# A change to a kernel

A Trainium2 kernel in Tile. Each change is traced through the code before it is run; then its result is given, and at the end why.

## The inputs

From the reference program:

~~~python
kernel_name = 'mk_adj_resnorm_d4_adj_256_0c1270'
~~~

The reference program's inputs, by name, type and shape:

~~~text
x: float32 [128, 128, 256]
adj: float32 [128, 128]
L0_gnn_W_lin: float32 [256, 256]
L0_gnn_W_val: float32 [256, 256]
L0_gnn_a: float32 [4, 64]
L0_gnn_W_out: float32 [256, 256]
L0_gnn_src: int32 [512]
L0_gnn_dst: int32 [512]
L1_gnn_W1: float32 [256, 512]
L1_gnn_W2: float32 [512, 1024]
L1_gnn_W3: float32 [1024, 256]
L2_gnn_W: float32 [3, 256, 256]
L2_gnn_bias: float32 [256]
L3_gnn_W1: float32 [512, 256]
L3_gnn_b1: float32 [512]
L3_gnn_g1: float32 [512]
L3_gnn_be1: float32 [512]
L3_gnn_W2: float32 [256, 512]
L3_gnn_b2: float32 [256]
L3_gnn_g2: float32 [256]
L3_gnn_be2: float32 [256]
~~~

## The kernel

This version passes the check below. Parts that the changes do not touch are left out, as marked.

~~~python
from contextlib import ExitStack
import concourse.bass as bass
import concourse.tile as tile
from concourse import mybir
from concourse.masks import make_identity
from concourse._compat import with_exitstack
F32 = mybir.dt.float32
I32 = mybir.dt.int32
BF16 = mybir.dt.bfloat16
AF = mybir.ActivationFunctionType
ALU = mybir.AluOpType
AX = mybir.AxisListType
PSUM = bass.MemoryType.PSUM
DRAM = bass.MemoryType.DRAM
SLOPE = 0.2
LOG_EPS = 1e-8
# ... lines 17 to 22 stand in the diff
    nc = tc.nc
    B, N, D = x.shape
    H, DH = a.shape
    E = src.shape[0]
    P = 128
    assert N == P and D == 2 * P and E == 4 * P and H * DH == D and DH == 64
    NE = E // P
    DC = D // P
    QB = 4
    NQ = B // QB
    R = QB * H
    F1, F2 = w1.shape[1], w2.shape[1]
    K1, K2 = F1 // P, F2 // P
# ... lines 36 to 40 left out
    def ctile(shape, name, dtype=F32, pool=const):
        return pool.tile(shape, dtype, tag=name, name=name)
    def ps(name):
        return psum.tile([P, 512], F32, tag="ps", name=name)
# ... lines 45 to 47 left out
    att_dram = [ctile([N * N + E, R], f"attd{q}", pool=dram) for q in range(2)]
    ident = ctile([P, P], "ident")
    make_identity(nc, ident)
    eps = ctile([P, 1], "eps")
    nc.vector.memset(eps, EPS)
    ones = ctile([P, P], "ones")
    nc.vector.memset(ones, 1.0)
# ... lines 55 to 62 left out
    def batch_norm(stats, c, vecs, scale, shift, slot):
# ... lines 64 to 67 left out
        nc.vector.tensor_scalar(t[:, 3:4], t[:, 0:1], b, b, op0=ALU.add, op1=ALU.subtract)
        nc.vector.reciprocal(t[:, 2:3], t[:, 2:3])
# ... lines 70 to 85 left out
    def norm_apply(pool, r, mv, sd):
        n = r.shape[1]
        rs = pool.tile([P, n], F32, tag="ln_rs", name="ln_rs", bufs=3)
        nc.vector.reciprocal(rs, sd)
# ... lines 90 to 95 left out
    with ExitStack() as phase:
        cst = phase.enter_context(tc.tile_pool(name="cst", bufs=1))
        class Quad:
            pe = None
        class Seven:
            def __init__(self, mm, part, out):
                self.mm, self.part, self.out = mm, part, out
            def p1(self):
                self.y = ps("y")
                self.mm(self.y, "A11", "B11", True)
                self.k1 = self.part(self.y, 0)
            def p5(self):
                self.z = ps("z")
                self.mm(self.z, "S1", "T1", True)
            def p2(self):
                x = ps("x")
                self.mm(x, "A12", "B21", True)
                self.out(0, 0, x, self.k1)
            def p6(self):
                self.mm(self.y, "S2", "T2", False)
                self.k2 = self.part(self.y, 1)
            def p7(self):
                self.mm(self.y, "S3", "T3", False)
                self.k3 = self.part(self.y, 2)
                self.out(1, 1, self.z, self.k3)
            def p4(self):
                self.mm(self.y, "A22", "T4", False)
                self.out(1, 0, self.y, None)
            def p3(self):
                self.mm(self.z, "S4", "B22", False)
                self.out(0, 1, self.z, self.k2)
# ... lines 127 to 137 left out
        quads = [Quad() for _ in range(NQ)]
        def cload(shape, name, ap, eng=None, dtype=F32, pool=cst):
# ... lines 140 to 142 left out
        ws = phase.enter_context(tc.tile_pool(name="ws", bufs=2))
        wk = phase.enter_context(tc.tile_pool(name="wk", bufs=2))
        def load_x(q, tag="xr", bufs=3, pool=wk):
            t = pool.tile([P, QB, D], F32, tag=tag, name=f"{tag}{q}", bufs=bufs)
            nc.sync.dma_start(t, x[q * QB:(q + 1) * QB].rearrange("b n d -> n b d"))
            return t
        quads[0].xr = load_x(0)
        wqv = cload([P, DC, 2 * D], "wqv", w_qv_t.rearrange("(c p) f -> p c f", p=P))
        a_sb = cload([P, N], "adj", adj)
        a_bc = ctile([P, D], "a_bc", pool=cst)
        wt_t = ctile([P, N], "wt_t", pool=cst)
        split_t = ctile([P, 2, N], "split_t", pool=cst)
        diag_bc = ctile([P, N], "diag_bc", pool=cst)
        ahat_t = ctile([P, N], "ahat_t", pool=cst)
        src_idx = ctile([P, NE], "src_idx", I32, cst)
        dst_idx = ctile([P, NE], "dst_idx", I32, cst)
        att_idx = ctile([P, NE], "att_idx", I32, cst)
        log_col = ctile([P, NE], "log_col", pool=cst)
        keep_f = ctile([R, E], "keep_f", BF16, cst)
# ... lines 162 to 167 stand in the diff
            copy = copy or nc.vector.tensor_copy
            s = quads[k]
            s.xts = []
            for j in range(0, QB, 2):
                pt = ps("pt").rearrange("p (b c n) -> p b c n", b=2, c=DC)
                for t in range(2):
                    for c in range(DC):
                        nc.tensor.transpose(pt[:, t, c, :], xg[:, j + t, c * P:(c + 1) * P], ident)
                xt = temp("xt").rearrange("p (b c n) -> p b c n", b=2, c=DC)
                copy(xt, pt)
                s.xts.append(xt)
        def values(k, i, copy=None, qt=None, xv=None):
            copy = copy or nc.vector.tensor_copy
            s = quads[k]
            if i == 0:
                s.qt = wk.tile([P, QB, D], F32, tag="xb", name=f"qt{k}", bufs=1) if qt is None else qt
                s.xv = ws.tile([P, QB, D], F32, tag="xv", name=f"xv{k}", bufs=3) if xv is None else xv
            pq = ps("pq")
            for c in range(DC):
                nc.tensor.matmul(pq, s.xts[i // 2][:, i % 2, c, :], wqv[:, c, :], start=(c == 0), stop=(c == DC - 1))
            nc.scalar.copy(s.qt[:, i, :], pq[:, :D])
            copy(s.xv[:, i, :], pq[:, D:])
            if i == QB - 1 and k > 0:
                spill(k)
# ... lines 192 to 195 left out
        def weight_blocks(w, t):
            b = {f"B{c + 1}{h + 1}": w[:, c, h * 256:(h + 1) * 256] for c in range(2) for h in range(2)}
            b.update(T1=b["B12"], T2=t[:, 0], T3=t[:, 1], T4=t[:, 2])
            sums_b(b, b)
            return b
# ... lines 201 to 215 left out
        def queries(k, room):
            s = quads[k]
            s.qt = wk.tile([P, QB, D], F32, tag="xb", name=f"qt{k}", bufs=1)
            s.xv = ws.tile([P, QB, D], F32, tag="xv", name=f"xv{k}", bufs=3)
            a = node_blocks(s.xts, room)
            def part(bank, i):
                nc.scalar.copy(room[2 + i], bank)
                return room[2 + i]
            def out(row, col, bank, kept_):
                to = (s.qt, s.xv)[col][:, 2 * row:2 * row + 2, :].rearrange("p b d -> p (b d)")
                if kept_ is None:
                    nc.scalar.copy(to, bank)
                else:
                    nc.vector.tensor_add(to, bank, kept_)
            return Seven(node_product(a, queries.blocks), part, out)
        def gather(k):
            quads[k].z = {c: z_buffer(k, c) for c in range(NE - 1)}
            for t in range(2):
                for c in range(NE - 1):
                    gather_one(k, t, c)
        def z_buffer(k, c):
            return ws.tile([P, QB * D], F32, tag="zs", name=f"zs{k}_{c}", bufs=NE - 1)
        def gather_one(k, t, c):
            s = quads[k]
            idx, op = ((src_idx, ALU.bypass), (dst_idx, ALU.add))[t]
# ... lines 241 to 249 stand in the diff
            for c in range(NE):
                pz = ps("pz")
                nc.tensor.matmul(pz, onehot[:, c * P:(c + 1) * P], s.qt[:, 2 * h:2 * h + 2, :], start=True, stop=True)
                nc.scalar.copy(s.z[c][:, h * 512:(h + 1) * 512], pz)
        def sorted_scores(k, perm, chunks=range(NE)):
            s = quads[k]
            if 0 in chunks:
                s.pe = ps("pe")
            for c in chunks:
                nc.tensor.matmul(s.pe[:R, :], s.es[:, c, :], perm[:, c, :], start=(c == 0), stop=(c == NE - 1))
# ... lines 260 to 266 stand in the diff
            nc.vector.tensor_mul(z3, z3, a_bc.unsqueeze(1).to_broadcast([P, QB, D]))
            nc.vector.reduce_sum(s.es[:, c, :], z.rearrange("p (r d) -> p r d", d=DH), axis=AX.X)
            if weight is not None:
                nc.vector.tensor_scalar(s.es[:, c, :], s.es[:, c, :], weight[:, c:c + 1], None, op0=ALU.add)
            elif c == NE - 1:
# ... lines 272 to 313 stand in the diff
            return wk.tile([P, R * N], F32, tag="adc", name="adc", bufs=1)
        def by_row(k, j, copy=None):
            s = quads[k]
            if j == 0:
                s.adc = adc_tile().rearrange("p (r s) -> p r s", r=R)
            (copy or nc.scalar.copy)(s.adc[:, j * H:(j + 1) * H, :],
                                     s.ad.rearrange("p (s r) -> p r s", r=R)[:, j * H:(j + 1) * H, :])
        def aggregate(k):
            s = quads[k]
            s.yts = yts = []
            for j in range(0, QB, 2):
                py = ps("py").rearrange("p (b c n) -> p b c n", b=2, c=DC)
                for t in range(2):
                    for dc in range(DC):
                        for h in range(2):
                            r0 = (j + t) * H + dc * 2 + h
                            d0 = dc * P + h * DH
                            nc.tensor.matmul(py[h * DH:(h + 1) * DH, t, dc, :], s.xv[:, j + t, d0:d0 + DH], s.adc[:, r0, :],
                                             start=True, stop=True, tile_position=(0, h * DH))
                yt = temp("yt").rearrange("p (b c n) -> p b c n", b=2, c=DC)
                nc.scalar.copy(yt, py)
                yts.append(yt)
        def stage_a(k):
            s = quads[k]
            yts = s.yts
            for j in range(0, QB, 2):
                po = ps("po").rearrange("p (b d) -> p b d", d=D)
                for t in range(2):
                    for dc in range(DC):
                        nc.tensor.matmul(po[:, t, :], yts[j // 2][:, t, dc, :], wo[:, dc, :],
                                         start=(dc == 0), stop=(dc == DC - 1))
                xj = s.xr[:, j:j + 2, :]
                nc.vector.tensor_add(xj, xj, po)
                layer_norm(wk, xj)
        def mix1(k, j):
            s = quads[k]
            pm = ps("pm").rearrange("p (b c n) -> p b c n", b=2, c=DC)
            for t in range(2):
                for dc in range(DC):
                    nc.tensor.matmul(pm[:, t, dc, :], s.xr[:, j + t, dc * P:(dc + 1) * P], wt_t,
                                     start=True, stop=True)
            mx = temp("mx").rearrange("p (b c n) -> p b c n", b=2, c=DC)
            nc.scalar.copy(mx, pm)
            if j == 0:
                s.mx = {}
                s.h1 = {}
                s.m2 = m2_tile().rearrange("p (t c b n) -> p t c b n", t=7, c=2, b=2)
            s.mx[j] = mx
        def first(k, i):
            s = quads[k]
            ph = ps("ph")
            for dc in range(DC):
                nc.tensor.matmul(ph, s.mx[i // 2 * 2][:, i % 2, dc, :], w1_sb[:, dc, :],
# ... lines 367 to 371 left out
        def first_seven(k):
            s = quads[k]
            room = room_of("adc", 4)
            a = node_blocks([s.mx[0], s.mx[2]], room)
            def part(bank, i):
                to = room[2 + i % 2]
                nc.scalar.copy(to, bank)
                return to
            def out(row, col, bank, kept_):
                h1 = temp("h1")
                if kept_ is not None:
                    nc.vector.tensor_add(h1, bank, kept_)
                nc.scalar.activation(h1, bank if kept_ is None else h1, AF.Relu)
                for t in range(2):
                    for c in range(2):
                        s.h1[2 * row + t, 2 * col + c] = h1[:, (2 * t + c) * P:(2 * t + c + 1) * P]
            return Seven(node_product(a, first_seven.blocks), part, out)
        B11, B21, B22, T1, T2, T3, T4 = range(7)
        def m2_tile():
            return wk.tile([P, 7 * 2 * 2 * N], F32, tag="m2", name="m2", bufs=1)
        def mix2(k, i):
            s = quads[k]
            pm = ps("pm2").rearrange("p (r c n) -> p r c n", r=2, n=N)
            for c in range(K1):
                nc.tensor.matmul(pm[:, c // 2, c % 2, :], s.h1[i, c], wt_t, start=True, stop=True)
            m2 = [s.m2[:, t, :, i % 2, :] for t in range(7)]
            if i < 2:
                nc.vector.tensor_copy(s.m2[:, B11:B21 + 1, :, i, :], pm)
                return
            nc.scalar.copy(m2[B22], pm[:, 1])
            nc.vector.tensor_sub(m2[T1], pm[:, 0], m2[B11])
            nc.vector.tensor_sub(m2[T3], m2[B22], pm[:, 0])
# ... lines 404 to 407 left out
        def second_sums():
            blocks = {"A11": w2_sb[:, :2, :512], "A12": w2_sb[:, 2:, :512], "A21": w2_sb[:, :2, 512:],
                      "A22": w2_sb[:, 2:, 512:], "S1": w2_s[:, 0], "S2": w2_s[:, 1], "S4": w2_s[:, 2]}
            blocks["S3"] = blocks["A21"]
            sums_a(blocks, blocks)
            second.blocks = blocks
        def second(k, between):
            s = quads[k]
            s.h2 = [wk.tile([P, 2, QB, N], F32, tag="h2", name=f"h2_{g}", bufs=4) for g in range(4)]
            y, z, x = [None] * 2, [None] * 2, [None] * 2
            p1, u2, u3 = [None] * 2, [None] * 2, [None] * 2
            def product(bank, g, blk_a, blk_b):
                new = bank[g] is None
                if new:
                    bank[g] = ps("ph2").rearrange("p (i b n) -> p i b n", i=2, b=2)
                wa = second.blocks[blk_a]
# ... lines 424 to 430 left out
            def keep(to, g, name):
                to[g] = temp(name).rearrange("p (i b n) -> p i b n", i=2, b=2)
                nc.scalar.copy(to[g], y[g])
# ... lines 434 to 437 left out
            def relu(g, row, col, src_=None):
                h = block(g, row, col)
                nc.scalar.activation(h, h if src_ is None else src_, AF.Relu)
            def after(i):
                for f in between.get(i, ()):
                    f()
            product(y, 0, "A11", B11)
            keep(p1, 0, "p1")
            after(0)
            product(y, 1, "A11", B11)
            keep(p1, 1, "p1")
            after(1)
            product(x, 0, "A12", B21)
            total(0, 0, 0, x, p1)
# ... lines 452 to 462 left out
            total(1, 0, 0, x, p1)
# ... lines 464 to 491 left out
        def third(k, j):
            s = quads[k]
            p3 = ps("p3")
            for t in range(2):
                for f in range(K2):
                    if f == K2 // 2:
                        yield
                    nc.tensor.matmul(p3[:, t * D:(t + 1) * D], s.h2[f // 2][:, f % 2, j + t, :], w3_sb[:, f, :],
                                     start=(f == 0), stop=(f == K2 - 1))
                if t == 0:
                    yield
            s3 = temp("s3")
            nc.scalar.copy(s3, p3)
            if j == 0:
                s.s3 = {}
            s.s3[j] = s3
        def third_mix(k, j):
            s = quads[k]
            po = ps("po1")
            nc.tensor.matmul(po, wt_t, s.s3[j], start=True, stop=True)
            xj = s.xr[:, j:j + 2, :]
            nc.vector.tensor_add(xj, xj, po.rearrange("p (b d) -> p b d", d=D))
            s.mv = norm_stats(wk, xj)
        def third_norm(k, j):
            s = quads[k]
            xj = s.xr[:, j:j + 2, :]
            norm_apply(wk, xj, s.mv, norm_root(wk, s.mv))
            if j == 0:
                s.xb = wk.tile([P, QB, D], F32, tag="xb", name=f"xb{k}", bufs=1)
            nc.gpsimd.tensor_add(s.xb[:, j:j + 2, :], xj, bias.unsqueeze(1).to_broadcast([P, 2, D]))
        def stage_e(k):
            s = quads[k]
            mss, po, pt = {}, None, None
            def mix(i):
                nonlocal pt
                ms = wk.tile([P, 3 * DC * N], F32, tag="ms", name="ms").rearrange("p (k c n) -> p k c n", k=3, c=DC)
                pm = ps("pm3").rearrange("p (c k n) -> p c k n", c=DC, k=2)
# ... lines 529 to 531 left out
                nc.scalar.copy(ms[:, 1:3].rearrange("p k c n -> p c k n"), pm)
                pt = ps("pt3")[:, :DC * N].rearrange("p (c n) -> p c n", c=DC)
                for dc in range(DC):
                    nc.tensor.transpose(pt[:, dc, :], s.xr[:, i, dc * P:(dc + 1) * P], ident)
                nc.vector.tensor_mul(ms[:, 0], pt, diag_bc.unsqueeze(1).to_broadcast([P, DC, N]))
                mss[i] = ms
            def prod(i):
                nonlocal po
                if i % 2 == 0:
                    po = ps("po2").rearrange("p (b d) -> p b d", d=D)
# ... lines 542 to 549 left out
            yield
            prod(0)
            yield
            mix(2)
            prod(1)
            yield
            mix(3)
            layer_norm(wk, s.xr[:, 0:2, :])
            prod(2)
            yield
            prod(3)
            layer_norm(wk, s.xr[:, 2:4, :])
            nc.sync.dma_start(x3_dram[k], s.xr.rearrange("p b d -> p (b d)"))
        def stage_f(k):
            s = quads[k]
            wide = [wk.tile([P, 3 * DC * N], F32, tag="ms", name="ag") for _ in range(DC)]
            ag = [w[:, :QB * N] for w in wide]
            s.spare = [w[:, QB * N:] for w in wide]
            pas = [ps("pa") for _ in range(DC)]
# ... lines 569 to 572 left out
            for dc, pa in enumerate(pas):
                nc.scalar.copy(ag[dc], pa)
            s.ag = ag
        def hidden_sums():
            blocks = {f"A{o + 1}{h + 1}": l3w1[:, h, o * 256:(o + 1) * 256] for o in range(2) for h in range(2)}
            for i in range(4):
                blocks[f"S{i + 1}"] = l3w1_s[:, i]
            sums_a(blocks, blocks)
            hidden.blocks = blocks
# ... lines 582 to 584 left out
        def hidden(k, room):
# ... lines 586 to 591 left out
            def mm(bank, i, j, new):
                for f in range(2):
                    nc.tensor.matmul(bank[:, f * half:(f + 1) * half], hidden.blocks[i][:, f * P:(f + 1) * P], b[j],
                                     start=new and f == 0, stop=f == 1, skip_group_check=True)
            def part(bank, i):
                nc.scalar.copy(room[1 + i], bank)
                return room[1 + i]
            def out(row, col, bank, kept_):
                to = zt[:, 2 * row:2 * row + 2, col * half:(col + 1) * half]
                bank = bank.rearrange("p (f n) -> p f n", f=2)
                if kept_ is None:
                    nc.scalar.copy(to, bank)
# ... lines 604 to 611 left out
        def hidden_last(k, c):
# ... lines 613 to 615 left out
            ph = ps("ph3")
# ... lines 617 to 622 left out
        cst2 = phase.enter_context(tc.tile_pool(name="cst2", bufs=1))
        wo = ctile([P, DC, D], "wo", pool=cst2)
        w1_sb = ctile([P, DC, F1], "w1", pool=cst2)
        w1_s = ctile([P, 3, F1 // 2], "w1_s", pool=cst2)
# ... lines 627 to 635 left out
        def scratch(name, dtype=F32):
            if not halves_left:
                t = wk.tile([P, 2, E], F32, tag="h2", name=name, bufs=4)
                halves_left.extend((t[:, 1], t[:, 0]))
            t = halves_left.pop()
            return t if dtype == F32 else t.bitcast(dtype)
        def run(*parts):
            for p in parts:
                p()
        def iteration(k):
            a, c, b, e, g = k - 1, k, k + 1, k + 2, k + 3
            has_c, has_b, has_e, has_g = c < NQ, b < NQ, e < NQ, g < NQ
            if has_b and b > 2:
# ... lines 649 to 655 stand in the diff
                score(e, 0)
# ... lines 657 to 664 stand in the diff
                if has_b:
                    for j, i in enumerate((1, 3, 8, 10)):
                        between[i].append(lambda j=j: by_row(b, j))
                if has_g:
                    between[11].append(lambda: values_in(g, quads[g].xg))
                second(c, between)
            if has_g and g + 1 < NQ:
# ... lines 672 to 677 stand in the diff
            if not has_c:
# ... lines 679 to 691 stand in the diff
                q.p7()
            run(h.p2, h.p6)
            next(steps, None)
# ... lines 695 to 701 stand in the diff
            run(h.p4, h.p3)
            hidden_stats(a)
            if has_g:
# ... lines 705 to 711 stand in the diff
                attention(e)
                scatter(e)
            rest = third(c, 2)
            if not has_b:
                next(rest)
                third_mix(c, 0)
                third_norm(c, 0)
                for _ in rest:
                    pass
                third_mix(c, 2)
                third_norm(c, 2)
                quads[c].layer2 = stage_e(c)
                next(quads[c].layer2)
                return
            mix1(b, 0)
            mix1(b, 2)
            third_mix(c, 0)
            next(rest)
            w = first_seven(b)
            third_norm(c, 0)
            next(rest)
            run(w.p1, w.p5, w.p2)
            next(rest)
            w.p6()
            next(rest, None)
            w.p7()
            third_mix(c, 2)
            w.p4()
            w.p3()
            third_norm(c, 2)
            quads[c].layer2 = stage_e(c)
            next(quads[c].layer2)
            for i in range(QB):
                mix2(b, i)
# ... lines 746 to 800 stand in the diff
            for t, ap in ((0, src), (1, dst)):
                nc.scalar.dma_start(cols_i[:, t, :], ap.rearrange("(c p) -> p c", p=P))
            for t, ap in ((0, src), (1, dst)):
                nc.scalar.dma_start(rows_i[t], bass.AP(tensor=ap.tensor, offset=ap.offset, ap=[[0, P], [1, E]]))
            nc.scalar.dma_start(a_bc, bass.AP(tensor=a.tensor, offset=a.offset, ap=[[0, P], [1, D]]))
            pos = scratch("pos")
            nc.gpsimd.iota(pos, pattern=[[1, E]], base=0, channel_multiplier=0,
                           allow_small_or_imprecise_dtypes=True)
            small = [wk.tile([P, NE], F32, tag=f"small{i}", name=f"small{i}", bufs=1) for i in range(8)]
            pos_col, key_col, rank, pair_col, count, again, picked, weight = small
            nc.gpsimd.iota(pos_col, pattern=[[P, NE]], base=0, channel_multiplier=1,
                           allow_small_or_imprecise_dtypes=True)
            borrowed = m2_tile()
            zero = borrowed[:, :N * R]
            nc.gpsimd.memset(zero, 0.0)
            nc.vector.memset(keep_f, 0.0)
            nc.vector.memset(keep_b, 0.0)
            ends = wk.tile([P, 4, NE], F32, tag="ends", name="ends", bufs=1)
            nc.vector.tensor_copy(ends[:, :2, :], cols_i)
            nc.vector.scalar_tensor_tensor(key_col, ends[:, 0, :], float(E), pos_col, op0=ALU.mult, op1=ALU.add)
            adj_idx = wk.tile([P, NE], I32, tag="adj_idx", name="adj_idx", bufs=1)
            nc.vector.scalar_tensor_tensor(adj_idx, ends[:, 0, :], float(N), ends[:, 1, :], op0=ALU.mult, op1=ALU.add)
            onehot = scratch("onehot")
            nc.vector.tensor_scalar(onehot, rows_i[0], pos_col[:, 0:1], None, op0=ALU.is_equal)
            nc.vector.scalar_tensor_tensor(onehot, rows_i[1], pos_col[:, 0:1], onehot, op0=ALU.is_equal, op1=ALU.add)
            key_row = scratch("key_row")
            nc.vector.scalar_tensor_tensor(key_row, rows_i[0], float(E), pos, op0=ALU.mult, op1=ALU.add)
            less = scratch("less")
            for c in range(NE):
                nc.vector.tensor_scalar(less, key_row, key_col[:, c:c + 1], 0.0, op0=ALU.is_lt, op1=ALU.add,
# ... lines 831 to 834 left out
            src_wide = wk.tile([P, NE, R], F32, tag="src_wide", name="src_wide", bufs=1)
            nc.vector.tensor_copy(src_wide, ends[:, 0, :].unsqueeze(2).to_broadcast([P, NE, R]))
# ... lines 837 to 840 left out
            quads[1].xr = load_x(1)
            nc.sync.dma_start(wo, w_out_t.rearrange("(c p) f -> p c f", p=P))
            nc.sync.dma_start(att_dram[0][:N * N, :].rearrange("(t s) r -> t (s r)", s=N), zero)
            quads[2].xr = load_x(2)
            nc.sync.dma_start(w1_sb, w1.rearrange("(c p) f -> p c f", p=P))
            nc.sync.dma_start(att_dram[1][:N * N, :].rearrange("(t s) r -> t (s r)", s=N), zero)
            quads[3].xg = load_x(3, "xg", 1, ws)
# ... lines 848 to 857 left out
            quads[0].z = {c: z_buffer(0, c) for c in range(NE - 1)}
            quads[0].z[NE - 1] = z2[:, 0, :]
            values_in(0, quads[0].xr, nc.scalar.copy)
            for h in range(2):
                for i in range(2):
                    values(0, 2 * h + i, nc.scalar.copy,
                           xv=borrowed[:, N * R:N * R + QB * D].rearrange("p (b d) -> p b d", d=D))
                ends_sum(0, h, onehot)
            pair_row = scratch("pair_row")
            nc.vector.scalar_tensor_tensor(pair_row, rows_i[1], float(N), rows_i[0], op0=ALU.mult, op1=ALU.add)
            nc.vector.scalar_tensor_tensor(pair_col, ends[:, 1, :], float(N), ends[:, 0, :], op0=ALU.mult, op1=ALU.add)
            same = scratch("same")
            for c in range(NE):
                nc.vector.tensor_scalar(same, pair_row, pair_col[:, c:c + 1], 0.0, op0=ALU.is_equal, op1=ALU.add,
# ... lines 872 to 875 left out
            nc.vector.scalar_tensor_tensor(weight, picked, LOG_EPS, count, op0=ALU.add, op1=ALU.mult)
            nc.scalar.activation(weight, weight, AF.Ln)
            nc.vector.scalar_tensor_tensor(ends[:, 3, :], again, DROP, weight, op0=ALU.mult, op1=ALU.add)
            nc.vector.scalar_tensor_tensor(weight, pos_col, float(N * N), pair_col, op0=ALU.add, op1=ALU.subtract)
            nc.vector.tensor_mul(weight, weight, again)
            nc.vector.tensor_add(ends[:, 2, :], weight, pair_col)
            pc = ps("pcol")[:, :NE * 4].rearrange("p (c t) -> p c t", t=4)
# ... lines 883 to 887 left out
            pr = ps("src_row")
            for c in range(NE):
                nc.tensor.matmul(pr[:R, :], src_wide[:, c, :], perm[:, c, :], start=(c == 0), stop=(c == NE - 1))
            src_row = scratch("src_row")
            nc.scalar.copy(src_row[:R, :], pr[:R, :])
            values_in(1, quads[1].xr, nc.scalar.copy)
            for c in range(2):
                score(0, c, ends[:, 3, :])
                values(1, 2 * c, nc.scalar.copy)
                values(1, 2 * c + 1, nc.scalar.copy)
            nc.vector.tensor_tensor(keep_f[:, 1:], src_row[:R, 1:], src_row[:R, :E - 1], op=ALU.is_equal)
            nc.vector.tensor_tensor(keep_b[:, :E - 1], src_row[:R, 1:], src_row[:R, :E - 1], op=ALU.is_equal)
            for rs, kp in ((reset_f, keep_f), (reset_b, keep_b)):
                nc.vector.tensor_scalar(rs, kp, 1.0, BIG, op0=ALU.subtract, op1=ALU.mult)
            for c in range(2, NE):
                score(0, c, ends[:, 3, :])
            sorted_scores(0, perm, range(NE - 1))
            sorted_columns((0, 1))
# ... lines 906 to 982 stand in the diff
            for k in range(1, NQ + 1):
                iteration(k)
    with ExitStack() as phase:
        bufs = phase.enter_context(tc.tile_pool(name="bufs", bufs=1))
        cst = phase.enter_context(tc.tile_pool(name="cst3", bufs=1))
        keep = phase.enter_context(tc.tile_pool(name="keep", bufs=1))
        wk = phase.enter_context(tc.tile_pool(name="wk3", bufs=2))
        st2 = ctile([P, DC, NQ, 6], "st2", pool=cst)
        NZ, NT = 8, 4
        def buf(name, tag="zbuf"):
            return bufs.tile([P, 2 * QB * N], F32, tag=tag, name=name, bufs=NZ if tag == "zbuf" else NT)
        def load_z(q):
            if q == NQ - 1:
                return [kept["z"][:, 2 * h:2 * h + 2, :] for h in range(2)]
            z = [buf(f"zl{q}_{h}").rearrange("p (c n) -> p c n", c=2) for h in range(2)]
# ... lines 998 to 1002 left out
        diag2 = ctile([P, DC, P], "diag2", pool=cst)
        shift_bc = ctile([P, D], "shift_bc", pool=cst)
        wide = ctile([P, DC, P], "wide", pool=cst)
# ... lines 1006 to 1008 left out
        def spread(o):
            nc.vector.tensor_scalar(wide[:, o, :], ident, sh2[:, o:o + 1], None, op0=ALU.mult)
            nc.vector.tensor_scalar(diag2[:, o, :], ident, sc2[:, o:o + 1], None, op0=ALU.mult)
        with tc.manual_schedule(engines=None):
            ws_ = ctile([P, 4, 2, P], "l3w2_s", pool=cst)
# ... lines 1014 to 1021 left out
            def plain(q, z, jobs, last=False):
                ag = out_tile(q)
                po = [ps("po3") for _ in range(DC)]
# ... lines 1025 to 1034 left out
            class Pair:
                pass
# ... lines 1037 to 1062 left out
            def kept_copy(d, name):
                t = bufs.tile([P, QB * N], F32, tag="part", name=name, bufs=3)
                nc.scalar.copy(t, d.y)
                return t
            def result(d, o, t, bank=None, part=None):
                ag = outs[d.q + t][:, o, :]
                if bank is None:
                    nc.scalar.copy(ag, d.y)
# ... lines 1071 to 1077 left out
            def pair(d, old, new):
                if d:
                    d.y, d.x, d.zb = ps("y3"), ps("x3p"), ps("z3")
# ... lines 1081 to 1083 left out
                    d.p1 = kept_copy(d, "p1_3")
# ... lines 1085 to 1096 left out
                if d:
# ... lines 1098 to 1103 left out
                    result(d, 0, 0, d.x, d.p1)
# ... lines 1105 to 1118 left out
            for q in range(0, NQ - 2, 2):
                if q + 2 < NQ - 2:
                    pairs.append(begin(q + 2))
# ... lines 1122 to 1124 left out
                pair(pairs[d], pairs[d - 1] if d else None, pairs[d + 1] if d + 1 < n else None)
            for c in range(K3):
                relu(z_last, c)
            pair(None, pairs[-1], None)
            plain(NQ - 2, z_last, [(o, c) for o in range(DC) for c in range(K3)], True)
            x3s, sums, mvs, coefs = {}, {}, {}, {}
# ... lines 1131 to 1134 left out
            def scaled(q):
                ag = outs[q]
                pt = [ps("pt3").rearrange("p (b d) -> p b d", d=D) for _ in range(2)]
                for o in range(DC):
                    if q > 0:
                        halves(q, o, ag)
                    for j in range(2):
                        nc.tensor.transpose(pt[0][:, j, o * P:(o + 1) * P], ag[:, o, j * N:(j + 1) * N], ident)
                if q == 0:
                    pr = ps("shift_ps")[:, :D]
                    nc.tensor.matmul(pr, ones, wide.rearrange("p o n -> p (o n)"), start=True, stop=True)
                    nc.scalar.copy(shift_bc, pr)
# ... lines 1147 to 1151 left out
                nc.tensor.matmul(pt[1], ident, x3s[q][:, 2:, :], start=False, stop=True, skip_group_check=True)
# ... lines 1153 to 1203 left out
def kernel(**inputs):
# ... lines 1205 to 1234 left out
    for name, a in given.items():
        a = _np.ascontiguousarray(a)
        arrays[f"in_{name}_dram"] = a
        args.append(nc.dram_tensor(f"in_{name}_dram", a.shape, _mybir.dt.from_np(a.dtype), kind="ExternalInput").ap())
# ... lines 1239 to 1243 left out
~~~

## The check

Each version is built for the chip and then run in the instruction-level simulator with its race detector on. The run must end, and the outputs must be finite and agree with the reference within bounds. A version can fail by a data race, a semaphore race, a deadlock, NaN or inf, wrong values, a read of memory that it has not written, or a refusal by the build. The simulator fills memory that was never written with NaN and refuses most reads of bytes that still belong to an earlier tile. Tile gives a tile its slot at its first write; tiles of one tag take their slots in the order in which the code first writes them, while other ready work may be reordered; a deadlock over slots is found when the kernel is built.

## Change 1, to the kernel above

~~~diff
--- before.py
+++ after.py
@@ -17,6 +17,7 @@
 EPS = 1e-5
 BIG = 1e38
 DROP = -1e30
+GAP = 32
 @with_exitstack
 def gnn_stack(ctx: ExitStack, tc: tile.TileContext, x, adj, w_qv_t, a, w_out_t, src, dst,
               w1, w2, w3, l2_w, l2_bias, l3_w1_t, l3_b1, l3_g1, l3_be1, l3_w2_t, l3_b2, l3_g2, l3_be2, out):
@@ -162,6 +163,10 @@
         keep_b = ctile([R, E], "keep_b", BF16, cst)
         reset_f = ctile([R, E], "reset_f", BF16, cst)
         reset_b = ctile([R, E], "reset_b", BF16, cst)
+        scores = ctile([P, NE, GAP], "scores", pool=cst)
+        pair = ctile([GAP + R, E], "pair", pool=cst)
+        nc.vector.memset(scores, 0.0)
+        nc.vector.memset(pair, 0.0)
         def temp(name):
             return wk.tile([P, 512], F32, tag="t", name=name, bufs=6)
         def values_in(k, xg, copy=None):
@@ -241,9 +246,10 @@
             nc.gpsimd.indirect_dma_start(out=s.z[c], out_offset=None, in_=s.qd,
                                          in_offset=bass.IndirectOffsetOnAxis(ap=idx[:, c:c + 1], axis=0),
                                          compute_op=op)
-        def gather_last(k):
-            quads[k].z[NE - 1] = z_buffer(k, NE - 1)
-            for t in range(2):
+        def gather_last(k, steps=range(2)):
+            if 0 in steps:
+                quads[k].z[NE - 1] = z_buffer(k, NE - 1)
+            for t in steps:
                 gather_one(k, t, NE - 1)
         def ends_sum(k, h, onehot):
             s = quads[k]
@@ -260,7 +266,7 @@
         def score(k, c, weight=None):
             s = quads[k]
             if c == 0:
-                s.es = ws.tile([P, NE, R], F32, tag="es", name=f"es{k}", bufs=1)
+                s.es = scores[:, :, :R]
             z = s.z[c]
             nc.vector.scalar_tensor_tensor(z, z, SLOPE, z, op0=ALU.mult, op1=ALU.max)
             z3 = z.rearrange("p (b d) -> p b d", d=D)
@@ -272,42 +278,45 @@
                 nc.vector.tensor_add(s.es, s.es, log_col.unsqueeze(2).to_broadcast([P, NE, R]))
         def softmax_parts(k):
             s = quads[k]
-            pe = s.pe
-            if pe is None:
-                pe = ps("pe")
+            f, m = pair[:R], wk.tile([R, E], F32, tag="m", name="m", bufs=1)
+            rows = s.pe[:R, :] if s.pe is not None else None
+            if rows is None:
+                rows = f
+                pe = ps("pe")[:, :P]
+                nc.tensor.transpose(pe, scores.rearrange("p c r -> p (c r)"), ident)
                 for c in range(NE):
-                    nc.tensor.transpose(pe[:R, c * P:(c + 1) * P], s.es[:, c, :], ident)
-            f = wk.tile([R, E], F32, tag="f", name="f", bufs=1)
-            nc.vector.tensor_tensor_scan(f, reset_f, pe[:R, :], initial=0.0, op0=ALU.add, op1=ALU.max)
+                    nc.scalar.copy(f[:, c * P:(c + 1) * P], pe[c * GAP:c * GAP + R, :])
             yield
-            m = wk.tile([R, E], F32, tag="m", name="m", bufs=1)
-            nc.vector.tensor_tensor_scan(m[:, ::-1], reset_b[:, ::-1], f[:, ::-1], initial=0.0,
+            nc.vector.tensor_tensor_scan(m, reset_f, rows, initial=0.0, op0=ALU.add, op1=ALU.max)
+            yield
+            nc.vector.tensor_tensor_scan(m[:, ::-1], reset_b[:, ::-1], m[:, ::-1], initial=0.0,
                                          op0=ALU.add, op1=ALU.max)
             yield
-            nc.vector.tensor_sub(f, pe[:R, :], m)
+            nc.vector.tensor_sub(f, rows, m)
+            yield
             nc.scalar.activation(f, f, AF.Exp)
             yield
             nc.vector.tensor_tensor_scan(m, keep_f, f, initial=0.0, op0=ALU.mult, op1=ALU.add)
             yield
-            nc.vector.tensor_tensor_scan(m[:, ::-1], keep_b[:, ::-1], m[:, ::-1], initial=0.0,
+            nc.vector.tensor_tensor_scan(pair[GAP:, ::-1], keep_b[:, ::-1], m[:, ::-1], initial=0.0,
                                          op0=ALU.mult, op1=ALU.max)
-            s.ex, s.den = f, m
         def attention(k):
             s = quads[k]
-            pa = ps("pat")[:, :2 * NE * R].rearrange("p (s c r) -> p s c r", s=2, c=NE)
-            for i, t in ((0, s.ex), (1, s.den)):
-                for c in range(NE):
-                    nc.tensor.transpose(pa[:, i, c, :], t[:, c * P:(c + 1) * P], ident[:R, :R])
+            pa = ps("pat")[:, :NE * (GAP + R)].rearrange("p (c r) -> p c r", c=NE)
+            for c in range(NE):
+                nc.tensor.transpose(pa[:, c, :], pair[:, c * P:(c + 1) * P], ident[:GAP + R, :GAP + R])
             rden = wk.tile([P, NE, R], F32, tag="rden", name="rden", bufs=1)
-            nc.vector.reciprocal(rden, pa[:, 1])
+            nc.vector.reciprocal(rden, pa[:, :, GAP:])
             s.at = wk.tile([P, NE, R], F32, tag="at", name="at", bufs=1)
-            nc.vector.tensor_mul(s.at, rden, pa[:, 0])
-        def scatter(k):
+            nc.vector.tensor_mul(s.at, rden, pa[:, :, :R])
+        def scatter(k, between=None):
             s = quads[k]
             ad = att_dram[k % 2]
             for c in range(NE):
                 nc.gpsimd.indirect_dma_start(out=ad, out_offset=bass.IndirectOffsetOnAxis(ap=att_idx[:, c:c + 1], axis=0),
                                              in_=s.at[:, c, :], in_offset=None)
+                if between:
+                    between(c)
             s.ad = wk.tile([P, N * R], F32, tag="ad", name=f"ad{k}", bufs=1)
             nc.sync.dma_start(s.ad, ad[:N * N, :].rearrange("(t s) r -> t (s r)", s=N))
         def adc_tile():
@@ -649,7 +658,7 @@
                 quads[b].xr = load_x(b)
             if has_c:
                 late_sums(c)
-            parts = quads[a].layer2 if a > 0 else iter(())
+            parts = quads[a].layer2
             for _ in range(3):
                 next(parts, None)
             if has_e:
@@ -657,8 +666,11 @@
                 gather_last(e)
             for _ in parts:
                 pass
+            steps = softmax_parts(e) if has_e else iter(())
             if has_c:
                 between = {i: [] for i in range(14)}
+                between[11].append(lambda: next(steps, None))
+                between[12] += [lambda: next(steps, None)] * 2
                 if has_e:
                     for c_, i in enumerate((0, 2, 7)):
                         between[i].append(lambda c_=c_: score(e, c_ + 1))
@@ -672,6 +684,7 @@
                 quads[g + 1].xg = load_x(g + 1, "xg", 1, ws)
             if has_c:
                 room = room_of("m2", 7)
+            next(steps, None)
             if has_g:
                 q = queries(g, room[:5])
             stage_f(a)
@@ -679,13 +692,12 @@
                 for i in range(K3):
                     hidden_last(a, i)
                 return
-            steps = softmax_parts(e) if has_e else iter(())
-            next(steps, None)
             h = hidden(a, room[5:] + room[2:4])
             if has_g:
-                run(q.p1, q.p5, q.p2)
-                next(steps, None)
-                q.p6()
+                q.p1()
+            next(steps, None)
+            if has_g:
+                run(q.p5, q.p2, q.p6)
             run(h.p1, h.p5)
             next(steps, None)
             if has_g:
@@ -695,7 +707,6 @@
             if has_g:
                 run(q.p4, q.p3)
                 spill(g)
-            next(steps, None)
             h.p7()
             if has_b:
                 aggregate(b)
@@ -705,7 +716,6 @@
                 gather(g)
             if has_b:
                 stage_a(b)
-            next(steps, None)
             for _ in third(c, 0):
                 pass
             if has_e:
@@ -746,55 +756,54 @@
         def iteration_0():
             late_sums(0)
             between = {i: [] for i in range(14)}
-            steps = softmax_parts(1)
-            for i in range(5):
-                between[i].append(lambda: next(steps, None))
-            between[5] = [lambda: attention(1), lambda: scatter(1)]
-            between[6] = [lambda: score(2, 0), lambda: gather_last(2)]
-            for c, i in ((1, 8), (2, 10)):
+            between[0] = [lambda: score(2, 0), lambda: gather_last(2, range(1))]
+            between[3] = [lambda: attention(1), lambda: scatter(1), lambda: gather_last(2, range(1, 2))]
+            for c, i in ((1, 2), (2, 5)):
                 between[i].append(lambda c=c: score(2, c))
             second(0, between)
             gather(3)
+            rest = third(0, 0)
+            next(rest)
+            first_seven.blocks = weight_blocks(w1_sb, w1_s)
+            for j in range(QB):
+                by_row(1, j, nc.vector.tensor_copy if j % 2 else None)
+            next(rest)
+            aggregate(1)
             score(2, NE - 1)
-            first_seven.blocks = weight_blocks(w1_sb, w1_s)
+            next(rest)
+            stage_a(1)
+            for _ in rest:
+                pass
+            steps = softmax_parts(2)
+            for _ in range(5):
+                next(steps)
+            third_mix(0, 0)
+            rest = third(0, 2)
+            next(rest)
+            third_norm(0, 0)
+            mix1(1, 0)
+            mix1(1, 2)
+            next(rest)
+            w = first_seven(1)
+            for _ in steps:
+                pass
+            run(w.p1, w.p5, w.p2)
+            next(rest)
+            attention(2)
+            scatter(2)
+            w.p6()
+            next(rest, None)
+            w.p7()
+            third_mix(0, 2)
+            w.p4()
+            w.p3()
+            third_norm(0, 2)
+            quads[0].layer2 = stage_e(0)
+            next(quads[0].layer2)
+            for i in range(QB):
+                mix2(1, i)
             queries.blocks = weight_blocks(wqv, wqv_s)
             hidden_sums()
-            for _ in third(0, 0):
-                pass
-            steps = softmax_parts(2)
-            next(steps)
-            for j in (0, 1):
-                by_row(1, j)
-            for _ in third(0, 2):
-                pass
-            next(steps)
-            for j in (2, 3):
-                by_row(1, j)
-            third_mix(0, 0)
-            third_norm(0, 0)
-            third_mix(0, 2)
-            third_norm(0, 2)
-            aggregate(1)
-            stage_a(1)
-            for _ in steps:
-                pass
-            parts = stage_e(0)
-            next(parts)
-            attention(2)
-            scatter(2)
-            mix1(1, 0)
-            mix1(1, 2)
-            next(parts)
-            w = first_seven(1)
-            run(w.p1, w.p5, w.p2)
-            next(parts)
-            w.p6()
-            next(parts)
-            w.p7()
-            next(parts, None)
-            run(w.p4, w.p3)
-            for i in range(QB):
-                mix2(1, i)
         def start():
             cols_i = wk.tile([P, 2, NE], I32, tag="cols_i", name="cols_i", bufs=1)
             rows_i = [scratch(f"row_i{t}", I32) for t in range(2)]
@@ -906,77 +915,83 @@
             sorted_scores(0, perm, (NE - 1,))
             sorted_columns((2, 3))
             steps = softmax_parts(0)
-            for _ in range(3):
+            for _ in range(5):
                 next(steps)
             for t, to in enumerate((src_idx, dst_idx, att_idx, log_col)):
                 nc.vector.tensor_copy(to, pc[:, :, t])
             quads[1].z = {0: z2[:, 1, :], 1: z_buffer(1, 1), 2: z_buffer(1, 2), 3: z2[:, 0, :]}
             for c in range(NE):
                 gather_one(1, 0, c)
-            gather_one(1, 1, 0)
+            for _ in steps:
+                pass
             values_in(2, quads[2].xr, nc.scalar.copy)
             values(2, 0, nc.scalar.copy, qt=l3w1_s.rearrange("p t f -> p (t f)").rearrange("p (b d) -> p b d", d=D))
+            attention(0)
+            scatter(0, lambda c: gather_one(1, 1, c))
             mixing = scratch("mixing").rearrange("p (i n) -> p i n", i=4)
             adj_t, diag, an = (mixing[:, i, :] for i in range(3))
+            sums = wk.tile([P, 6], F32, tag="sums", name="sums", bufs=1)
             pr = ps("adjt_ps")[:, :N]
             nc.tensor.transpose(pr, a_sb, ident)
+            values(2, 1, nc.scalar.copy)
+            nc.vector.tensor_mul(diag, a_sb, ident)
             nc.vector.tensor_copy(adj_t, pr)
+            pr = ps("diag_ps")[:, :N]
+            nc.tensor.matmul(pr, ones, diag, start=True, stop=True)
             nc.vector.tensor_mul(wt_t, adj_t, adj_t)
             nc.gpsimd.affine_select(split_t[:, 0, :], adj_t, pattern=[[-1, N]], base=0, channel_multiplier=1,
                                     compare_op=ALU.is_gt, fill=0.0)
             nc.gpsimd.affine_select(split_t[:, 1, :], adj_t, pattern=[[1, N]], base=0, channel_multiplier=-1,
                                     compare_op=ALU.is_gt, fill=0.0)
-            nc.vector.tensor_mul(diag, a_sb, ident)
-            pr = ps("diag_ps")[:, :N]
-            nc.tensor.matmul(pr, ones, diag, start=True, stop=True)
             nc.vector.tensor_copy(diag_bc, pr)
-            values(2, 1, nc.scalar.copy)
-            for _ in steps:
-                pass
-            attention(0)
-            scatter(0)
-            for c in range(1, NE):
-                gather_one(1, 1, c)
-            for i in (2, 3):
-                values(2, i, nc.scalar.copy)
             nc.vector.tensor_add(an, a_sb, ident)
-            sums = wk.tile([P, 6], F32, tag="sums", name="sums", bufs=1)
             nc.vector.tensor_mul(diag, an, ident)
             nc.vector.reduce_sum(sums[:, 0:1], an, axis=AX.X)
             nc.vector.reduce_sum(sums[:, 1:2], diag, axis=AX.X)
+            values(2, 2, nc.scalar.copy)
             pr = ps("col_ps")[:, :1]
             nc.tensor.matmul(pr, an, ones[:, 0:1], start=True, stop=True)
             nc.vector.tensor_add(sums[:, 2:3], sums[:, 0:1], pr)
             nc.vector.tensor_sub(sums[:, 3:4], sums[:, 2:3], sums[:, 1:2])
+            values(2, 3, nc.scalar.copy)
             nc.scalar.activation(sums[:, 4:5], sums[:, 3:4], AF.Sqrt)
+            values_in(3, quads[3].xg, nc.scalar.copy)
+            quads[4].xg = load_x(4, "xg", 1, ws)
+            score(1, 0)
             dinv = sums[:, 5:6]
             nc.vector.reciprocal(dinv, sums[:, 4:5])
             nc.vector.tensor_scalar(diag, an, dinv, None, op0=ALU.mult)
+            values(3, 0, nc.scalar.copy)
             pr = ps("half_ps")[:, :N]
             nc.tensor.transpose(pr, diag, ident)
+            score(1, 1)
             nc.vector.tensor_scalar(ahat_t, pr, dinv, None, op0=ALU.mult)
-            second_sums()
-            values_in(3, quads[3].xg, nc.scalar.copy)
-            quads[4].xg = load_x(4, "xg", 1, ws)
-            score(1, 0)
-            for i in range(QB):
+            for i in range(1, QB):
                 values(3, i, nc.scalar.copy)
             for j in range(QB):
                 by_row(0, j, nc.vector.tensor_copy if j % 2 else None)
             aggregate(0)
-            score(1, 1)
+            gather(2)
+            score(1, 2)
             stage_a(0)
-            score(1, 2)
+            score(1, NE - 1)
             mix1(0, 0)
             mix1(0, 2)
-            gather(2)
             first(0, 0)
             first(0, 1)
-            score(1, NE - 1)
+            steps = softmax_parts(1)
+            next(steps)
             for i in range(QB):
                 if i > 0 and i + 1 < QB:
                     first(0, i + 1)
+                if i < 2:
+                    next(steps)
                 mix2(0, i)
+            next(steps)
+            second_sums()
+            next(steps)
+            for _ in steps:
+                pass
         with tc.manual_schedule(engines=None):
             start()
             iteration_0()
~~~

### Trace

1. The hunks in order.
 - `GAP = 32`.
 - Const tiles `scores` [128,4,32] and `pair` [48,512], both memset to zero.
 - `gather_last` gains `steps`.
 - `score` writes `scores[:, :, :R]` instead of an `es` tile of pool `ws`.
 - `softmax_parts`: one transpose, four ScalarE copies, one in-place scan; the denominator goes to `pair[GAP:]`. `attention`: 4 transposes of 48 rows instead of 8. `scatter` gains a callback.
 - `iteration`: `parts = quads[a].layer2` always, and the `next(steps)` calls move.
 - `iteration_0` is reordered to follow `iteration`: `stage_e(0)` is left open, and block sums move.
 - `start`: `gather(2)`, `second_sums`, the scores and the softmax of quad 1 move.

2. Shapes. QB=4, H=4, so R=16; NE=4, E=512. `scores.rearrange("p c r -> p (c r)")` is [128,128], and `pe` = `ps("pe")[:, :P]` is [128,128] in one bank. After the transpose, row 32c+r holds score (c,r). The copy reads `pe[c*GAP:c*GAP+R, :]`: partitions 0–15, 32–47, 64–79, 96–111, writing `f[:, c*128:...]` on partitions 0–15. Each start is a quadrant start, and ScalarE may read PSUM and write SBUF. Columns 16–31 of each chunk come from `nc.vector.memset(scores, 0.0)`, so nothing unwritten enters the transpose. Closed.

3. Do the scans compute the same thing? Before: f = forward scan, m = backward scan of f, then f = pe − m. Now m = forward scan of `rows`, m scanned backward in place with identical patterns, f = rows − m. Where `rows` is `f`, f is intact until the subtraction, which is elementwise in place. For quad 0, `rows = s.pe[:R, :]` in PSUM, the only PSUM input beside SBUF `m` or `reset_f`, so the Trainium skill's PSUM page (at most one PSUM tensor input per VectorE instruction) is satisfied. Same values.

4. The last scan writes `pair[GAP:, ::-1]`, partitions 32–47, from `keep_b` and `m`, both starting at partition 0. Does this meet the two-input hazard? The Trainium skill's VectorE page makes the hang depend on two SBUF inputs that start in different quadrants; here only the output differs. Closed.

5. `attention`: `pair[:, c*P:(c+1)*P]` is [48,128], identity `ident[:48,:48]`, output [128,48]; 4·48 = 192 fp32 columns, one bank. Rows 0–15 are exp, 16–31 zero from the memset, 32–47 the denominator. `reciprocal(rden, pa[:, :, GAP:])` reads only columns 32–47, so the zeros are not inverted. `tensor_mul(s.at, rden, pa[:, :, :R])` has one PSUM operand. Closed.

6. Is `pair` shadowed? `def pair(d, old, new)` in the later phase binds the same local name. `softmax_parts` and `attention` look it up when called, and all their calls happen in the first phase, before that `def` executes. Closed.

7. Does the generator finish before `attention`? Six yields, so seven `next` calls.
 - `iteration`: between[11] 1, between[12] 2, after `room_of` 1, after `q.p1()` 1, after `run(h.p1, h.p5)` 1, after `run(h.p2, h.p6)` 1. Total 7, also without `has_g`. Then `attention(e)`. The last score is at between[7], before 11.
 - Quad 0: 5, then drained, then `attention(0)`.
 - Quad 1: 1 + 2 + 1 + 1, then drained.
 - Quad 2: 5, then drained before `attention(2)`. All close.

8. Reuse of the single `scores` and `pair`. `score(1,0)` follows `sorted_scores(0, ...)`; `score(2,0)` in between[0] follows the transpose of quad 1 in `start`. `softmax_parts(1)` follows `attention(0)`; `softmax_parts(2)` follows `attention(1)`; iteration 1 handles quad 3 after `attention(2)`. Program order is write, read, rewrite throughout, and Tile orders recorded accesses. Closed.

9. `zs` slots (3). z(0,0..2) take all three; z(1,1), z(1,2) reuse two of them; z(2,0) takes the last. `gather(2)` now precedes `score(1, 2)`, yet z(2,2) needs the slot of z(1,2), which that score still reads. Is this a slot deadlock? The gather runs on GpSimd and waits; `score(1,2)` is VectorE work. What it needs is `gather_one(1,1,2)`, issued inside `scatter(0, ...)` ahead of `gather(2)`. VectorE work before it (`by_row`) needs the `ad` load after `scatter(0)`, also earlier. No dependence returns through `gather(2)`, so the score proceeds and releases the slot.

10. `iteration_0`: z(2,3) first written in between[0], after `score(2,0)` in the same list frees z(2,0). Its add comes at between[3]. `gather(3)` needs a third slot, freed only by `score(2, NE - 1)`. Before that score now stand `weight_blocks(w1_sb, w1_s)`, `by_row(1, ...)` and `aggregate(1)`. `by_row` reads `ad` from `scatter(1)`, issued before `gather(3)`: no cycle. `weight_blocks` calls `sums_b`, whose lines are left out. If its sums mixed GpSimd and VectorE in one chain, VectorE could wait behind the blocked gather. Nothing printed shows that, so it stays a residual risk.

11. `third(0, 0)` has three yields with K2 even: three `next`, then drained after `stage_a(1)`; `third_mix(0, 0)` then has `s.s3[0]`. `third(0, 2)`: three `next`, and `next(rest, None)` completes it before `third_mix(0, 2)`. Temps of tag `t` (6): s3, mx, mx, h1, s3, h1, then two more h1. The first s3 is freed by `third_mix(0,0)`, the second by `third_mix(0,2)`, before `w.p4`. mx stays readable until `w.p3`. Closed.

12. `room_of("adc", 4)` in `first_seven(1)` comes after `aggregate(1)`, the last reader of `adc`. `first_seven.blocks` is set before it; `queries.blocks` and `hidden_sums` come before iteration 1. `quads[0].layer2` is set after `third_norm(0, 2)`, and iteration 1 drains it before `stage_f(0)`. Closed.

13. `start` mixing block: `diag` is written before its matmul, and `diag_bc` is copied before `pr` is rebound. `second_sums` comes before `second(0)`. `scatter`'s callback adds to z(1,c) after all bypass gathers of quad 1. `values(2,3)` spills before `gather(2)`. Closed.

14. Space: `scores` 512 B replaces `es` 256 B; `pair` 2048 B replaces `f` 2048 B per partition. Growth is 256 B; the total cannot be formed. PSUM: `pe` at between[11] is short-lived, as copies end its use.

15. Weighing: no certain fault appears. The riskiest new access is the first write of z(2,2) ahead of `score(1, 2)`, closed because the gathers that score depends on are issued earlier, the last of them in `scatter(0, lambda c: gather_one(1, 1, c))`. The residue is the unseen engine choice in `sums_b` and the 256 B. The forecast is a pass.

Verdict before the run: it passes the check (chance of passing: 80 in 100).

### Result

The version passed the check.

## Why change 1 passed

A near version produced NaN or inf:

~~~text
NonfiniteError: x3d0_63 has 131072 nan elements, 100%
~~~

From that version to this one:

~~~diff
--- before.py
+++ after.py
@@ -659,5 +659,5 @@
             if has_c:
                 late_sums(c)
-            parts = quads[a].layer2 if a > 0 else iter(())
+            parts = quads[a].layer2
             for _ in range(3):
                 next(parts, None)
~~~

The easiest place to break was the handover of quad 0's `stage_e`. The old `iteration_0` ran it to the end with four `next(parts)` and one `next(parts, None)`, enough for its four printed `yield`s, so `if a > 0 else iter(())` was right there: iteration 1 had nothing left to do for quad 0's `stage_e`.

The changed `iteration_0` runs only `quads[0].layer2 = stage_e(0)` and one `next`. The rest, including both `layer_norm` calls and the closing `nc.sync.dma_start(x3_dram[k], ...)`, must be pulled by iteration 1, where a = 0. `parts = quads[a].layer2` supplies that generator, and `for _ in parts:` drains it before `stage_f(a)`.

The near version kept the guard, so iteration 1 received an empty iterator and quad 0's store was never emitted. Its message counts 131072 NaN elements, 100%: exactly P × QB × D = 128 × 4 × 256, one whole quad. The name `x3d0_63` is likely `x3_dram[0]`, whose creation is left out. The rule comes from the code and the check together: a Python generator emits instructions only as far as it is advanced, and the simulator fills unwritten memory with NaN.

The trace in hindsight. The forecast was right. Step 12 decided it: "`quads[0].layer2` is set after `third_norm(0, 2)`, and iteration 1 drains it before `stage_f(0)`". That is the drain whose absence gave NaN in the near version, though step 15 ranked the first write of z(2,2) as the riskiest access instead.

The recounts hold: six yields and seven `next` calls in step 7, 192 columns in step 5, 256 bytes of growth in step 14.

Step 10 left the engines of `sums_b` open and step 14 left the space total open, both on left-out lines; the pass settles both for the build and the simulator only. A chip run: not run.

To carry over. When a change leaves a generator of instructions unfinished for a later iteration, check that the later iteration's guard still picks that generator up, first trip included, and drains it through its final store.
